# A change to a kernel

A Trainium2 kernel in raw Bass. Each change is traced through the code before it is run; then its result is given, and at the end why.

## The inputs

From the reference program:

~~~python
kernel_name = 'mk_lm_tower_d1_tok_ids256_r4_a0401b'
~~~

The reference program's inputs, by name, type and shape:

~~~text
x: int32 [1, 2048]
L0_tok_emb: float32 [64, 128]
L0_tok_pos: float32 [8, 128]
L0_tok_lw1: float32 [128, 256]
L0_tok_lb1: float32 [256]
L0_tok_lw2: float32 [256, 128]
L0_tok_lb2: float32 [128]
L0_tok_lln_g: float32 [128]
L0_tok_lln_b: float32 [128]
L0_tok_pool_w: float32 [128, 128]
L0_tok_pool_b: float32 [128]
L0_tok_msg_w1: float32 [256, 128]
L0_tok_msg_b1: float32 [128]
L0_tok_msg_w2: float32 [128, 128]
L0_tok_msg_b2: float32 [128]
L0_tok_upd_w1: float32 [256, 128]
L0_tok_upd_b1: float32 [128]
L0_tok_upd_w2: float32 [128, 128]
L0_tok_upd_b2: float32 [128]
L0_tok_mln_g: float32 [128]
L0_tok_mln_b: float32 [128]
L0_tok_bc_w: float32 [128, 128]
L0_tok_bc_b: float32 [128]
L0_tok_fln_g: float32 [128]
L0_tok_fln_b: float32 [128]
L0_tok_head_w: float32 [128, 64]
L0_attn_qkv_w: float32 [64, 192]
L0_attn_qkv_b: float32 [192]
L0_attn_proj_w: float32 [64, 64]
L0_attn_proj_b: float32 [64]
L0_attn_rpb_table: float32 [127, 8]
L0_ffn_W_fx: float32 [64, 512]
L0_ffn_b_fx: float32 [512]
L0_ffn_W_x: float32 [64, 512]
L0_ffn_b_x: float32 [512]
L0_ffn_W_slice: float32 [64, 64]
L0_ffn_b_slice: float32 [64]
L0_ffn_W_q: float32 [64, 64]
L0_ffn_W_k: float32 [64, 64]
L0_ffn_W_v: float32 [64, 64]
L0_ffn_W_out: float32 [512, 64]
L0_ffn_b_out: float32 [64]
L0_ffn_temperature: float32 [1, 8, 1, 1]
~~~

## The kernel

This version passes the check below. Parts that the changes do not touch are left out, as marked.

~~~python
from contextlib import ExitStack
import concourse.bass as bass
from concourse import mybir
ALU = mybir.AluOpType
ACT = mybir.ActivationFunctionType
F32 = mybir.dt.float32
BF16 = mybir.dt.bfloat16
I32 = mybir.dt.int32
AX = mybir.AxisListType
P = 128
T = 2048
V = 64
C = 8
D = 128
N = T // C
PAIRS = C // 2
ROUNDS = 3
DIST = 5
H = 8
DH = V // H
BINS = 127
G = 64
DF = 64
TILES = T // P
SPAN = 512
SPANS = T // SPAN
HG = 4
EPS = 1e-5
RSQRT_SEED = float(0x5F3759DF)
LEFT, RIGHT = 192, -190
BAND = LEFT - RIGHT
STRIP = BAND + P
SHIFT_ROW = 64
PROBS = 6
LAG = 2
VW = DH + 1
FAST_RANGE = 40.0
FAR = 2 * T
Q_PARTS = [0, 0, 0, 1, 1, 2]
K_PARTS = [0, 1, 2, 0, 1, 0]
SLOTS = 6 * DH
ATT_STEPS = SPANS * 2 * TILES
PACKS = {
    "early": [("emb2", D), ("pos2", PAIRS * D), ("vocab_id", 1), ("lln_g", 1), ("lln_b", 1), ("lb1", 2),
              ("pool_b", 1), ("msg_b1", 1), ("msg_b2", 1), ("upd_b1", 1), ("mln_g", 1), ("mln_b", 1), ("bc_b", 1),
              ("fln_g", 1), ("fln_b", 1), ("qk_scale", 1), ("part_pick", 3), ("ident", P)],
    "mlp": [("lw1", 2 * D), ("lw2", 2 * D), ("lb2b", D), ("pool_w", D)],
    "msg": [("msg_w1", 2 * D), ("msg_w2T", D), ("upd_w1", 2 * D), ("upd_w2", D), ("upd_b2row", D),
            ("count_fix", DIST * (DIST - 1)), ("ones", P), ("center", P), ("head_w", V), ("bc_w", D)],
    "attn": [("qk_w", P), ("v_w", V), ("proj_w", V)],
    "ffn": [("wxT", 4 * P), ("slice2", 2 * G), ("b_slice8", H * G), ("temp", H), ("b_outb", V)],
    "small": [("w_qT", DF), ("w_kT", DF), ("w_vT", DF), ("w_out", H * V)],
}
def segments(span, J):
    x0 = span * SPAN - J * P
    a = min(max(RIGHT - x0, 0), SPAN)
    b = min(max(LEFT - x0, 0), SPAN)
    return [(lo, hi, kind) for lo, hi, kind in ((0, a, 2), (a, b, 0), (b, SPAN, 1)) if hi > lo]
def band(span, J):
    for lo, hi, kind in segments(span, J):
        if kind == 0:
            return lo, hi, span * SPAN - J * P + lo - RIGHT
    return None
def step_order():
    blocks = [range(4 * b, 4 * b + 4) for b in range(SPANS)]
    order = [(0, g, J) for block in blocks for g in range(2) for J in block]
    for c in range(1, SPANS):
        far = [J for J in range(TILES) if not band(c, J)]
        near = [J for J in range(TILES) if band(c, J)]
        js = []
        while far or near:
            js += [q.pop(0) for q in (far, near) if q]
        order += [(c, g, J) for g in range(2) for J in js]
    return order
def tower(nc, ids_dram, line_in, far_in, packs, out):
    with ExitStack() as ctx:
        def sb(name, shape, dt=F32):
            return ctx.enter_context(nc.sbuf_tensor(name, shape, dt))
        pk = {}
        W = {}
        for name, pieces in PACKS.items():
            rows = DF if name == "small" else P
            pk[name] = sb("pack_" + name, [rows, sum(n for _, n in pieces)])
            at = 0
            for piece, n in pieces:
                W[piece] = pk[name][:, at:at + n]
                at += n
        ident = W["ident"]
        wT = sb("wT", [P, 4, T])
        prob = sb("prob", [P, PROBS, 2, SPAN])
        hosts = {"wT": [wT[:, :, :].rearrange("p a t -> p (a t)"), 0],
                 "prob": [prob[:, :, :, :].rearrange("p a b t -> p (a b t)"), 0]}
        def carve(host, n):
            flat, at = hosts[host]
            hosts[host][1] += n
            return flat[:, at:at + n]
# ... lines 97 to 103 left out
        zn = carve("wT", 2 * D).rearrange("p (b d) -> p b d", b=2)
        nat = wT[:, :, :].rearrange("p a t -> p (a t)")[:, 0:TILES * (P + V)].rearrange("p (t n) -> p t n", t=TILES)
        combT = carve("prob", T).rearrange("p (n c) -> p n c", c=C)
        pos2 = W["pos2"].rearrange("p (a d) -> p a d", a=PAIRS)
# ... lines 108 to 118 left out
        bcT = sb("bcT", [P, N])
        st = sb("st", [P, TILES, 6])
        mv = sb("mv", [P, TILES, 2])
        rs = sb("rs", [P, 4, TILES])
        rsi = sb("rsi", [P, TILES], I32)
        line = sb("line", [H, STRIP])
        line_max = sb("line_max", [H, 3])
        end_diag = sb("end_diag", [H, 2 * H])
        ends = sb("ends", [P, 2, H])
        strip = sb("strip", [P, H, BAND])
        h1 = sb("h1", [P, TILES, V])
        xa = sb("xa", [P, TILES, P])
        att = xa
        xT = sb("xT", [P, T])
# ... lines 133 to 140 left out
        fast = sb("fast", [P, 1], I32)
        vals = sb("vals", [P, 3, TILES, H, VW])
        early_vals = vals[:, :, :, :, :].rearrange("p a t h d -> p (a t h d)")
        fxT = early_vals[0:DF, 0:H * P]
# ... lines 145 to 152 left out
        row_s, rowT, row_bias = (Pg[:, i * T:(i + 1) * T] for i in range(3))
        row_max = sb("row_max", [P, 2])
        inv_temp = sb("inv_temp", [P, H])
        wc = sb("wc", [P, H * G])
# ... lines 157 to 170 left out
        sm4 = Pf[:, 4608:4620]
        final = Pf[:, 4620:5644].rearrange("p (t v) -> p t v", t=TILES)
        ps = ctx.enter_context(nc.psum_tensor("ps", [P, 8, 512], F32))
        parts_dram = nc.dram_tensor("parts_dram", (SPANS, 3, DH, 2, H, SPAN), BF16, kind="Internal").ap()
        far_dram = nc.dram_tensor("far_dram", (H, P, FAR), F32, kind="Internal").ap()
        line_dram = nc.dram_tensor("line_dram", (H, P, STRIP), F32, kind="Internal").ap()
# ... lines 177 to 180 left out
        head_mm nat_ok xa_ok x_T xT_ok qk_mm v_mm qk_ok v_ok vals_ok parts_ok parts_out zero_ok
        spread_ok path_ok far_out bias_in row_scores row_sum row_max_ok row_prob row_T rowT_ok row_pv row_rec row_done
        slow_step tail_step sq_ok sq_mm shift_val shift_ok fx_in qk2_mm qk2_ok gf_mm gf_ok fold2_mm fold2_ok
        k_in0 k_in1 k_in2 k_in3 q_in0 q_in1 q_in2 q_in3 scores exp_done band_done pv_done osb_ok att_T att_norm
# ... lines 185 to 187 left out
        S = {n: ctx.enter_context(nc.semaphore(n)) for n in names}
        class Chain:
            def __init__(self, eng, name):
                self.eng = eng
                self.go_on(name)
            def go_on(self, name):
                self.sem, self.n = S[name], 0
            def __call__(self, ins):
                self.n += 1
                ins.then_inc(self.sem, 1)
                self.eng.wait_ge(self.sem, self.n)
        def bank(b):
            return ps[:, b, :]
        steps = step_order()
        first = {}
        last = {}
        for n, (c, g, J) in enumerate(steps):
            first.setdefault(2 * c + g, n)
            last[2 * c + g] = n
        QKV_AT = [None, 1, 4, 7]
        BASE = [2 * TILES * (c + 1) for c in range(SPANS)]
        block = ctx.enter_context(nc.Block())
        @block.sync
        def _(sp):
            sp.dma_start(pk["early"][:, :], packs["early"]).then_inc(S["early_in"], 16)
            for half in range(2):
                sp.dma_start(ids[half * V:(half + 1) * V, :], ids_dram[half].partition_broadcast(V)
                             ).then_inc(S["ids_in"], 16)
            sp.dma_start(pk["mlp"][:, :], packs["mlp"]).then_inc(S["mlp_in"], 16)
            sp.dma_start(pk["msg"][:, :], packs["msg"]).then_inc(S["msg_in"], 16)
            sp.dma_start(line[:, :], line_in).then_inc(S["line_in"], 16)
            sp.dma_start(pk["attn"][:, :], packs["attn"]).then_inc(S["attn_in"], 16)
            sp.dma_start(pk["ffn"][:, :], packs["ffn"]).then_inc(S["ffn_in"], 16)
            sp.dma_start(pk["small"][:, :], packs["small"]).then_inc(S["ffn_in"], 16)
            sp.dma_start(fxT, packs["fx"]).then_inc(S["fx_in"], 16)
            sp.wait_ge(S["line_exp"], 1)
            sp.dma_start(line_dram, line[:, :].unsqueeze(1).to_broadcast([H, P, STRIP])).then_inc(S["line_out"], 16)
            sp.wait_ge(S["line_out"], 16)
            sp.dma_start(strip[:, :, :], bass.AP(line_dram.tensor, P - 1, [[STRIP - 1, P], [P * STRIP, H], [1, BAND]])
                         ).then_inc(S["strip_in"], 16)
            sp.wait_ge(S["zero_ok"], 3)
            def load_queries(c):
                at = 0
                for part, run in ((0, 3), (1, 2), (2, 1)):
                    sp.dma_start(Qs[at * DH:(at + run) * DH, c % 2, :, :].rearrange("p h t -> p (h t)"),
                                 parts_dram[c, part, :, 0].rearrange("d h t -> d (h t)").unsqueeze(0)
                                 .to_broadcast([run, DH, H * SPAN])).then_inc(S[f"q_in{c}"], 16)
                    at += run
            for c in range(SPANS):
                sp.wait_ge(S["parts_ok"], c + 1)
                for part in range(3):
                    sp.dma_start(parts_dram[c, part].rearrange("d s h t -> (s h) d t"), parts[:, c % 2, part, :]
                                 ).then_inc(S["parts_out"], 16)
                sp.wait_ge(S["parts_out"], 48 * (c + 1))
                at = 0
                for run in (3, 2, 1):
                    sp.dma_start(Ks[at * DH:(at + run) * DH, c, :, :].rearrange("p h t -> p (h t)"),
                                 parts_dram[c, 0:run, :, 1].rearrange("a d h t -> (a d) (h t)")
                                 ).then_inc(S[f"k_in{c}"], 16)
                    at += run
                if c < 2:
                    load_queries(c)
            sp.wait_ge(S["path_ok"], 1)
            is_fast = sp.value_load(fast[0:1, 0:1], min_val=0, max_val=1)
            with sp.If(is_fast != 0):
                for c in range(2, SPANS):
                    sp.wait_ge(S["scores"], (c - 1) * 2 * TILES * 2)
                    load_queries(c)
            with sp.Else():
                for h in range(H):
                    sp.dma_start(far_dram[h], far_in[h:h + 1, :].to_broadcast([P, FAR])).then_inc(S["far_out"], 16)
                for c in range(SPANS):
                    if c >= 2:
                        sp.wait_ge(S["row_done"], (c - 1) * 4 * H)
                        load_queries(c)
            for pr in range(2):
                ts = slice(8 * pr, 8 * pr + 8)
                sp.wait_ge(S["y_done"], pr + 1)
                sp.dma_start(out.rearrange("b (t p) v -> p (b t) v", p=P)[:, ts, :], final[:, ts, :]
                             ).then_inc(S["out_done"], 16)
            sp.wait_ge(S["out_done"], 32)
        @block.gpsimd
        def _(pool):
            nc.gpsimd.memset(Ks[:, :, :, :].rearrange("p c h t -> p (c h t)").bitcast(F32), 0.0).then_inc(S["zero_ok"], 1)
            pool.wait_ge(S["zero_ok"], 1)
            nc.gpsimd.memset(Ks[SHIFT_ROW:SHIFT_ROW + 32, :, :, :], 1.0).then_inc(S["zero_ok"], 1)
            pool.wait_ge(S["zero_ok"], 2)
            nc.gpsimd.memset(Qs[:, :, :, :].rearrange("p b h t -> p (b h t)").bitcast(F32), 0.0
                             ).then_inc(S["zero_ok"], 1)
            nc.gpsimd.memset(xa[:, :, V + 1:P], 0.0).then_inc(S["zero_ok"], 1)
            nc.gpsimd.memset(xa[:, :, V:V + 1], 1.0).then_inc(S["zero_ok"], 1)
            pool.wait_ge(S["attn_in"], 16)
            nc.gpsimd.tensor_tensor(squares[:, :], W["qk_w"], W["qk_w"], ALU.mult).then_inc(S["sq_ok"], 1)
            pool.wait_ge(S["shift_val"], 1)
            for b in range(2):
                nc.gpsimd.tensor_scalar(Qs[SHIFT_ROW:SHIFT_ROW + 32, b, :, :].rearrange("p h t -> p (h t)"),
                                        Ks[SHIFT_ROW:SHIFT_ROW + 32, 0, :, :].rearrange("p h t -> p (h t)"),
                                        shift[SHIFT_ROW:SHIFT_ROW + 32, 5:6], None, ALU.mult).then_inc(S["shift_ok"], 1)
            pool.wait_ge(S["shift_ok"], 2)
            pool.wait_ge(S["ends_ok"], 1)
            pool.wait_ge(S["fold2_ok"], 3)
            for kind in range(2):
                nc.gpsimd.tensor_copy(vals[:, 1 + kind, :, :, DH:VW],
                                      ends[:, kind, :].unsqueeze(1).unsqueeze(3).to_broadcast([P, TILES, H, 1])
                                      ).then_inc(S["vals_ok"], 1)
            for c in range(SPANS):
                pool.wait_ge(S["v_ok"], c + 1)
                for kind in range(2):
                    nc.gpsimd.tensor_tensor(vals[:, 1 + kind, 4 * c:4 * c + 4, :, 0:DH],
                                            vals[:, 0, 4 * c:4 * c + 4, :, 0:DH],
                                            ends[:, kind, :].unsqueeze(1).unsqueeze(3).to_broadcast([P, 4, H, DH]),
                                            ALU.mult).then_inc(S["vals_ok"], 1)
            def divided(k):
                wk = wn[:, k % 4, :].rearrange("p (h g) -> p h g", h=H)
                pool.wait_ge(S["sexp_sum"], k + 1)
                nc.gpsimd.tensor_tensor(wk, wk, s8[:, k % 4, :].unsqueeze(2).to_broadcast([P, H, G]), ALU.mult
                                        ).then_inc(S["w_ok"], 1)
            for k in range(TILES):
                divided(k)
        @block.tensor
        def _(pe):
            mm = nc.tensor.matmul
            tr = nc.tensor.transpose
            pe.wait_ge(S["z_ok"], 1)
            for a in range(PAIRS):
                t = tr(bank(0)[:, a * P:(a + 1) * P], h0[:, a, :], ident)
            t.then_inc(S["z_T"], 1)
            pe.wait_ge(S["mlp_in"], 16)
            pe.wait_ge(S["zT_in"], 1)
            for k in range(2):
                mm(bank(1 + k), W["lw1"][:, k * D:(k + 1) * D], zt, start=True, stop=True).then_inc(S["hid_mm"], 1)
            pe.wait_ge(S["fold_in"], 1)
# ... lines 320 to 419 left out
            cT = combT.rearrange("p n c -> p (n c)")
            for k in range(TILES):
                if k % 4 == 0:
                    pe.wait_ge(S["comb_ok"], k // 4 + 1)
# ... lines 424 to 429 left out
            def rows_turned(c):
                pe.wait_ge(S["xa_ok"], c + 1)
                if c >= 1:
                    pe.wait_ge(S["v_ok"], c)
                for s in range(4):
                    t = tr(bank(4)[:, s * P:(s + 1) * P], xa[:, 4 * c + s, :], ident)
                t.then_inc(S["x_T"], 1)
            def qkv(c):
                pe.wait_ge(S["xT_ok"], c + 1)
                if c >= 1:
                    pe.wait_ge(S["qk_ok"], 2 * c)
                mm(bank(5), W["qk_w"], xT[:, c * SPAN:(c + 1) * SPAN], start=True, stop=True).then_inc(S["qk_mm"], 1)
                for s in range(4):
                    t = mm(bank(4)[:, s * V:(s + 1) * V], xT[:, (4 * c + s) * P:(4 * c + s + 1) * P], W["v_w"],
                           start=(s == 0), stop=(s == 3), skip_group_check=True)
                t.then_inc(S["v_mm"], 1)
# ... lines 446 to 488 left out
            def turn(grp):
                pe.wait_ge(S["osb_ok"], grp + 1)
                for s in range(4):
                    t = tr(bank(6 + grp % 2)[:, s * P:(s + 1) * P], osb[:, grp % 2, s * P:(s + 1) * P], ident)
                t.then_inc(S["att_T"], 1)
            def att_turned(c, b):
                pe.wait_ge(S["att_norm"], 2 * c + 2)
                if c == 0:
                    pe.wait_ge(S["v_ok"], SPANS)
                    pe.wait_ge(S["qk_ok"], 2 * SPANS)
                else:
                    pe.wait_ge(S["wT_ok"], 4 * c)
                    pe.wait_ge(S["z_read"], c)
                for s in range(4):
                    t = tr(bank(b)[:, s * P:(s + 1) * P], att[:, 4 * c + s, :], ident)
                t.then_inc(S["a_T"], 1)
            def projection(c, b):
                pe.wait_ge(S["aT_ok"], c + 1)
                for s in range(4):
                    t = mm(bank(b)[:, s * V:(s + 1) * V], xT[:, (4 * c + s) * P:(4 * c + s + 1) * P], W["proj_w"],
                           start=(s == 0), stop=(s == 3), skip_group_check=True)
                t.then_inc(S["proj_mm"], 1)
            def x2_turned(c, b):
                pe.wait_ge(S["xa2_ok"], c + 1)
                for s in range(4):
                    t = tr(bank(b)[:, s * P:(s + 1) * P], xa[:, 4 * c + s, :], ident)
                t.then_inc(S["x2_T"], 1)
            def slice_logits(k, b, last_read):
                pe.wait_ge(S["x2T_ok"], k // 4 + 1)
                if last_read:
                    pe.wait_ge(S["slog_read"], last_read)
                mm(bank(b), xT[:, k * P:(k + 1) * P], wc[:, :], start=True, stop=True).then_inc(S["slog_mm"], 1)
            def weights_turned(k, b, last_read):
                pe.wait_ge(S["w_ok"], k + 1)
                pe.wait_ge(S["slog_read"], 4 * (k // 4) + 4)
                if last_read:
                    pe.wait_ge(S["wT_ok"], last_read)
                for a in range(4):
                    t = tr(bank(b)[:, a * P:(a + 1) * P], wn[:, k % 4, a * P:(a + 1) * P], ident)
                t.then_inc(S["w_T"], 1)
            def slice_sums(c, b):
                pe.wait_ge(S["wT_ok"], 4 * c + 4 if c < SPANS - 1 else 4 * c)
                for s in range(4):
                    for a in range(4):
                        t = mm(bank(b)[:, a * P:a * P + V + 2], wn[:, s, a * P:(a + 1) * P],
                               xa[:, 4 * c + s, 0:V + 2], start=(s == 0 and a == 0), stop=(s == 3 and a == 3),
                               skip_group_check=True)
                t.then_inc(S["z_mm"], 1)
            work = {}
            def at(n, f, *args):
                work.setdefault(n, []).append((f, args))
            for c in range(1, SPANS):
                at(QKV_AT[c], rows_turned, c)
                at(QKV_AT[c] + 1, qkv, c)
            for c in range(SPANS - 1):
                b0 = BASE[c]
                at(b0 + 4, att_turned, c, 4)
                at(b0 + 6, projection, c, 5)
                at(b0 + 12, x2_turned, c, 4)
                for s, n in enumerate((14, 15, 17, 18)):
                    k = 4 * c + s
                    at(b0 + n, slice_logits, k, 5 - s % 2, k - 1 if s >= 2 else 0)
                for s in range(4):
                    k = 4 * c + s
                    at(b0 + 22 + 2 * s, weights_turned, k, 5 - s % 2, k - 1 if s >= 2 else 0)
                at(b0 + 31, slice_sums, c, 5)
            for grp in range(2 * SPANS - 1):
                at(last[grp] + 3, turn, grp)
            def general(c):
                pe.wait_ge(S[f"q_in{c}"], 16 * 3)
                with pe.Fori(0, H) as h:
                    with pe.Fori(0, 4) as q:
                        u = 4 * H * c + 4 * h + q
                        pe.wait_ge(S["row_done"], u)
                        for k in range(SPANS):
                            t = mm(bank(k), Qs[0:SLOTS, c % 2, bass.ds(h, 1), bass.ds(q * P, P)],
                                   Ks[0:SLOTS, k, bass.ds(h, 1), :], start=True, stop=True)
                        t.then_inc(S["row_scores"], 1)
                        pe.wait_ge(S["row_prob"], u + 1)
                        for J in range(TILES):
                            t = tr(bank(4 + J // 4)[:, J % 4 * P:(J % 4 + 1) * P], row_s[:, J * P:(J + 1) * P], ident)
                        t.then_inc(S["row_T"], 1)
                        pe.wait_ge(S["rowT_ok"], u + 1)
                        for J in range(TILES):
                            t = mm(bank(0)[:, 0:VW], rowT[:, J * P:(J + 1) * P],
                                   vals[:, 0, J, bass.ds(h, 1), :], start=(J == 0), stop=(J == TILES - 1))
                        t.then_inc(S["row_pv"], 1)
            pe.wait_ge(S["path_ok"], 1)
            is_fast = pe.value_load(fast[0:1, 0:1], min_val=0, max_val=1)
            with pe.If(is_fast != 0):
                for n in range(ATT_STEPS + LAG):
                    for half in range(2):
                        if n < ATT_STEPS:
                            scores(n, half)
                        if n >= LAG:
                            values(n - LAG, half)
                    for f, args in work.get(n, ()):
                        f(*args)
                turn(2 * SPANS - 1)
            with pe.Else():
                for c in range(1, SPANS):
                    rows_turned(c)
                    qkv(c)
                pe.wait_ge(S["v_ok"], SPANS)
                pe.wait_ge(S["qk_ok"], 2 * SPANS)
                for c in range(SPANS):
                    pe.wait_ge(S[f"k_in{c}"], 16 * 3)
                for c in range(SPANS):
                    if c >= 1:
                        pe.wait_ge(S["wT_ok"], 4 * c)
                        pe.wait_ge(S["z_read"], c)
                    general(c)
                    if c < SPANS - 1:
                        att_turned(c, 4)
                        projection(c, 5)
                        x2_turned(c, 4)
                        for s in range(4):
                            slice_logits(4 * c + s, 5 - s % 2, 4 * c + s - 1 if s >= 2 else 0)
                        for s in range(4):
                            weights_turned(4 * c + s, 5 - s % 2, 4 * c + s - 1 if s >= 2 else 0)
                        slice_sums(c, 5)
            c = SPANS - 1
            att_turned(c, 0)
            projection(c, 1)
            x2_turned(c, 2)
            for s in range(4):
                slice_logits(4 * c + s, 3 + s, 0)
            for s in range(4):
                weights_turned(4 * c + s, (0, 1, 2, 7)[s], 0)
            pe.wait_ge(S["slog_read"], TILES)
            slice_sums(c, 3)
            pe.wait_ge(S["z_div"], 1)
# ... lines 621 to 638 left out
            pe.wait_ge(S["s_ok"], 1)
            pe.wait_ge(S["wT_ok"], TILES)
            for a in range(4):
                t = tr(bank(7)[0:G, a * P:(a + 1) * P], sa[:, a * G:(a + 1) * G], ident)
# ... lines 643 to 664 left out
        def _(dve):
# ... lines 666 to 684 left out
            def moments(tiles):
                for i, tile in enumerate(tiles):
                    ins = v.bn_stats(st[:, i, :], tile)
                link(ins)
                for i in range(len(tiles)):
                    ins = v.bn_aggr(mv[:, i, :], st[:, i, :])
                link(ins)
# ... lines 692 to 729 left out
            def softmax_shift():
# ... lines 731 to 747 left out
                link(v.scalar_tensor_tensor(out=shift[:, 6:7], in0=shift[:, 0:1], scalar=-2.0, in1=shift[:, 7:8],
                                            op0=ALU.mult, op1=ALU.add))
                v.tensor_scalar(fast[:, :], shift[:, 6:7], FAST_RANGE, None, ALU.is_le).then_inc(S["path_ok"], 1)
            fix = W["count_fix"].rearrange("p (j n) -> p j n", j=DIST)
            for r in range(ROUNDS):
# ... lines 753 to 803 left out
            def comb_moments(ks):
                for k in ks:
                    dve.wait_ge(S["nat_ok"], k + 1)
                    ins = v.bn_stats(st[:, k, :], nat[:, k, 0:P])
                link(ins)
                for k in ks:
                    ins = v.bn_aggr(mv[:, k, :], st[:, k, :])
                link(ins)
# ... lines 812 to 825 left out
            def bf16_parts(c):
                a, r_, pt = qk[:, c % 2, :], rest[:, c % 2, :], parts[:, c % 2, :, :]
                dve.wait_ge(S["qk_ok"], 2 * c + 2)
                link(v.tensor_tensor(r_, a, pt[:, 0, :], ALU.subtract))
                link(v.tensor_copy(pt[:, 1, :], r_))
                v.tensor_tensor(pt[:, 2, :], r_, pt[:, 1, :], ALU.subtract).then_inc(S["parts_ok"], 1)
            comb_moments(range(4))
            first_norm(range(4))
            comb_moments(range(4, TILES))
            bf16_parts(0)
            first_norm(range(4, TILES))
            dve.wait_ge(S["strip_in"], 16)
            def read_out(grp):
                dve.wait_ge(S["pv_done"], last[grp] + 1)
                if grp >= 2:
                    dve.wait_ge(S["att_T"], grp - 1)
                v.tensor_copy(osb[:, grp % 2, :], bank(6 + grp % 2)).then_inc(S["osb_ok"], 1)
            def normalise(grp):
                c, g = grp // 2, grp % 2
                dve.wait_ge(S["att_T"], grp + 1)
                o = bank(6 + grp % 2).rearrange("p (s j r) -> p s j r", s=4, j=HG)
                link(v.reciprocal(rec[:, :, :].unsqueeze(3), o[:, :, :, DH:VW]))
                a = att[:, 4 * c:4 * c + 4, g * HG * DH:(g + 1) * HG * DH]
                v.tensor_tensor(a.rearrange("p s (j d) -> p s j d", j=HG), o[:, :, :, 0:DH],
                                rec[:, :, :].unsqueeze(3).to_broadcast([P, 4, HG, DH]), ALU.mult
                                ).then_inc(S["att_norm"], 1)
            def att_turned(c, b):
                dve.wait_ge(S["a_T"], c + 1)
                v.tensor_copy(xT[:, c * SPAN:(c + 1) * SPAN], bank(b)).then_inc(S["aT_ok"], 1)
# ... lines 855 to 868 left out
            def x2_turned(c, b):
                dve.wait_ge(S["x2_T"], c + 1)
                v.tensor_copy(xT[:, c * SPAN:(c + 1) * SPAN], bank(b)).then_inc(S["x2T_ok"], 1)
            def slice_max(k, b):
                dve.wait_ge(S["slog_mm"], k + 1)
                s = k % 4
                lg = bank(b).rearrange("p (h g) -> p h g", h=H)
                wk = wn[:, s, :].rearrange("p (h g) -> p h g", h=H)
                link(v.tensor_reduce(m8[:, s, :], lg, AX.X, ALU.max))
                v.tensor_tensor(wk, lg, m8[:, s, :].unsqueeze(2).to_broadcast([P, H, G]), ALU.subtract
                                ).then_inc(S["slog_read"], 1)
            def slice_sum(k):
                s = k % 4
                wk = wn[:, s, :].rearrange("p (h g) -> p h g", h=H)
                dve.wait_ge(S["sexp"], k + 1)
                link(v.tensor_reduce(s8[:, s, :], wk, AX.X, ALU.add))
                v.reciprocal(s8[:, s, :], s8[:, s, :]).then_inc(S["sexp_sum"], 1)
            def weights_turned(k, b):
                dve.wait_ge(S["w_T"], k + 1)
                v.tensor_copy(wT[:, :, k * P:(k + 1) * P], bank(b).rearrange("p (a t) -> p a t", a=4)
                              ).then_inc(S["wT_ok"], 1)
            def sums_read(c, b):
                dve.wait_ge(S["z_mm"], c + 1)
                sums = bank(b).rearrange("p (a d) -> p a d", a=4)[:, :, 0:V + 2]
                if c == 0:
                    ins = v.tensor_copy(z[:, :, :], sums)
                else:
                    ins = v.tensor_tensor(z[:, :, :], z[:, :, :], sums, ALU.add)
                ins.then_inc(S["z_read"], 1)
                dve.wait_ge(S["z_read"], c + 1)
            work = {}
            def at(n, f, *args):
                work.setdefault(n, []).append((f, args))
            for c in range(1, SPANS):
                at(QKV_AT[c] + 2, bf16_parts, c)
            for grp in range(2 * SPANS - 1):
                at(last[grp] + 1, read_out, grp)
                at(last[grp] + 3, normalise, grp)
            for c in range(SPANS - 1):
                b0 = BASE[c]
                at(b0 + 4, att_turned, c, 4)
                at(b0 + 6, second_norm, c, 5, 0)
                at(b0 + 8, second_norm, c, 5, 1)
                at(b0 + 10, second_norm, c, 5, 2)
                at(b0 + 12, x2_turned, c, 4)
                for s, n in enumerate((15, 16, 18, 20)):
                    at(b0 + n, slice_max, 4 * c + s, 5 - s % 2)
                for s, n in enumerate((19, 21, 22, 24)):
                    at(b0 + n, slice_sum, 4 * c + s)
                for s, n in enumerate((24, 26, 28, 30)):
                    at(b0 + n, weights_turned, 4 * c + s, 5 - s % 2)
                at(b0 + 31, sums_read, c, 5)
            def general(c):
                with dve.Fori(0, H) as h:
                    with dve.Fori(0, 4) as q:
                        u = 4 * H * c + 4 * h + q
                        dve.wait_ge(S["bias_in"], 16 * (u + 1))
                        dve.wait_ge(S["row_scores"], u + 1)
                        v.tensor_tensor(row_s, ps[:, 0:4, :].rearrange("p b t -> p (b t)"), row_bias, ALU.add
                                        ).then_inc(S["row_sum"], 1)
                        dve.wait_ge(S["row_sum"], u + 1)
                        v.tensor_reduce(row_max[:, 0:1], row_s, AX.X, ALU.max, negate=True
                                        ).then_inc(S["row_max_ok"], 1)
                        dve.wait_ge(S["row_pv"], u + 1)
                        v.reciprocal(row_max[:, 1:2], bank(0)[:, DH:VW]).then_inc(S["row_rec"], 1)
                        dve.wait_ge(S["row_rec"], u + 1)
                        v.tensor_scalar(att[:, bass.ds(4 * c + q, 1), bass.ds(DH * h, DH)], bank(0)[:, 0:DH],
                                        row_max[:, 1:2], None, ALU.mult).then_inc(S["row_done"], 1)
                dve.wait_ge(S["row_done"], 4 * H * (c + 1))
                v.memset(row_max[:, :], 0.0).then_inc(S["att_norm"], 2)
            dve.wait_ge(S["path_ok"], 1)
            is_fast = dve.value_load(fast[0:1, 0:1], min_val=0, max_val=1)
            with dve.If(is_fast != 0):
                for n, (c, g, J) in enumerate(steps):
                    bd = band(c, J)
                    if bd:
                        lo, hi, x0 = bd
                        for pr in range(2):
                            s = 2 * n + pr
                            h = HG * g + 2 * pr
                            dve.wait_ge(S["exp_done"], s + 1)
                            v.tensor_tensor(prob[:, s % PROBS, :, lo:hi], prob[:, s % PROBS, :, lo:hi],
                                            strip[:, h:h + 2, x0:x0 + hi - lo], ALU.mult).then_inc(S["band_done"], 1)
                    for f, args in work.get(n, ()):
                        f(*args)
                read_out(2 * SPANS - 1)
                normalise(2 * SPANS - 1)
            with dve.Else():
                link.go_on("slow_step")
                for c in range(1, SPANS):
                    bf16_parts(c)
                for c in range(SPANS):
                    general(c)
                    if c < SPANS - 1:
                        att_turned(c, 4)
                        for part in range(3):
                            second_norm(c, 5, part)
                        x2_turned(c, 4)
                        for s in range(4):
                            slice_max(4 * c + s, 5 - s % 2)
                        for s in range(4):
                            slice_sum(4 * c + s)
                        for s in range(4):
                            weights_turned(4 * c + s, 5 - s % 2)
                        sums_read(c, 5)
            link.go_on("tail_step")
            c = SPANS - 1
            att_turned(c, 0)
            for part in range(3):
                second_norm(c, 1, part)
            x2_turned(c, 2)
            for s in range(4):
                slice_max(4 * c + s, 3 + s)
            for s in range(4):
                slice_sum(4 * c + s)
            sums_read(c, 3)
            link(v.tensor_scalar(norm_r, z[:, :, V], EPS, None, ALU.add))
            link(v.reciprocal(norm_r, norm_r))
            v.tensor_tensor(z[:, :, :], z[:, :, :], norm_r.unsqueeze(2).to_broadcast([P, 4, V + 2]), ALU.mult
                            ).then_inc(S["z_div"], 1)
            link(v.memset(zT[V:P, :], 0.0))
            dve.wait_ge(S["z_T2"], 1)
            v.tensor_copy(zT[0:V + 2, :], bank(4)[0:V + 2, :]).then_inc(S["zT_ok"], 1)
            dve.wait_ge(S["u_mm"], 1)
            v.tensor_copy(uT, bank(5)).then_inc(S["u_ok"], 1)
            dve.wait_ge(S["s_mm"], 1)
            sc = bank(3)[:, 0:4 * G].rearrange("p (a g) -> p a g", a=4)
            sav = sa.rearrange("p (a g) -> p a g", a=4)
            link(v.tensor_reduce(sm4[:, 0:4], sc, AX.X, ALU.max))
            v.tensor_tensor(sav, sc, sm4[:, 0:4].unsqueeze(2).to_broadcast([P, 4, G]), ALU.subtract
                            ).then_inc(S["s_max"], 1)
            dve.wait_ge(S["s_exp"], 1)
            link(v.tensor_reduce(sm4[:, 4:8], sav, AX.X, ALU.add))
            link(v.reciprocal(sm4[:, 8:12], sm4[:, 4:8]))
            v.tensor_tensor(sav, sav, sm4[:, 8:12].unsqueeze(2).to_broadcast([P, 4, G]), ALU.mult
                            ).then_inc(S["s_ok"], 1)
            dve.wait_ge(S["s_T"], 1)
            v.tensor_copy(saT, bank(7)[0:G, :]).then_inc(S["sT_ok"], 1)
            dve.wait_ge(S["m_mm"], 1)
            v.tensor_copy(mo, bank(0)[:, 0:4 * V].rearrange("p (a o) -> p a o", a=4)).then_inc(S["m_ok"], 1)
            link(v.tensor_tensor(h1[:, :, :], h1[:, :, :], W["b_outb"].unsqueeze(1).to_broadcast([P, TILES, V]),
                                 ALU.add))
            for pr in range(2):
                dve.wait_ge(S["y_T"], pr + 1)
                yv = bank(5 + pr).rearrange("p (s i o) -> p i s o", s=4, i=2)
                fin = final[:, 8 * pr:8 * pr + 8, :].rearrange("p (i s) o -> p i s o", i=2)
                res = h1[:, 8 * pr:8 * pr + 8, :].rearrange("p (i s) o -> p i s o", i=2)
                v.tensor_tensor(fin, res, yv, ALU.add).then_inc(S["y_done"], 1)
        @block.scalar
        def _(act):
# ... lines 1019 to 1049 left out
                        c = 4 * r + 2 * i
                        cp(combT[:, :, c:c + 2].rearrange("p n c -> p c n"),
                           bank(5 + i).rearrange("p (c n) -> p c n", c=2)).then_inc(S["pick_ok"], 1)
                if r == 0:
                    act.wait_ge(S["slice_mm"], 1)
                    act.wait_ge(S["temp_ok"], 1)
                    for h in range(H):
                        a(wc[:, h * G:(h + 1) * G], bank(7)[:, h * G:(h + 1) * G], ACT.Copy,
                          scale=inv_temp[:, h:h + 1]).then_inc(S["slice_ok"], 1)
                if r == 2:
                    for i, dst in enumerate([vo_fold[:, :]] + qk_fold):
                        act.wait_ge(S["fold2_mm"], 1 + i)
                        cp(dst, bank(5 + i)).then_inc(S["fold2_ok"], 1)
            act.wait_ge(S["line_ok"], 1)
            a(line[:, :], line[:, :], ACT.Exp).then_inc(S["line_exp"], 1)
            for k in range(TILES):
                act.wait_ge(S["head_mm"], k + 1)
                cp(nat[:, k, :], bank(k % 4)[:, 0:P + V]).then_inc(S["nat_ok"], 1)
            def rows_turned(c):
                act.wait_ge(S["x_T"], c + 1)
                cp(xT[:, c * SPAN:(c + 1) * SPAN], bank(4)).then_inc(S["xT_ok"], 1)
            def qkv(c):
                act.wait_ge(S["qk_mm"], c + 1)
                if c >= 2:
                    act.wait_ge(S["parts_ok"], c - 1)
                    act.wait_ge(S["parts_out"], 48 * (c - 1))
                a(qk[:, c % 2, :], bank(5), ACT.Copy, scale=W["qk_scale"]).then_inc(S["qk_ok"], 1)
                a(parts[:, c % 2, 0, :], bank(5), ACT.Copy, scale=W["qk_scale"]).then_inc(S["qk_ok"], 1)
                act.wait_ge(S["v_mm"], c + 1)
                cp(vals[:, 0, 4 * c:4 * c + 4, :, 0:DH],
                   bank(4)[:, 0:4 * V].rearrange("p (t h d) -> p t h d", t=4, h=H)).then_inc(S["v_ok"], 1)
            rows_turned(0)
            qkv(0)
            def slice_exp(k):
                act.wait_ge(S["slog_read"], k + 1)
                a(wn[:, k % 4, :], wn[:, k % 4, :], ACT.Exp).then_inc(S["sexp"], 1)
            work = {}
            def at(n, f, *args):
                work.setdefault(n, []).append((f, args))
            for c in range(1, SPANS):
                at(QKV_AT[c], rows_turned, c)
                at(QKV_AT[c] + 1, qkv, c)
            for c in range(SPANS - 1):
                for s, n in enumerate((17, 18, 20, 22)):
                    at(BASE[c] + n, slice_exp, 4 * c + s)
            act.wait_ge(S["path_ok"], 1)
            is_fast = act.value_load(fast[0:1, 0:1], min_val=0, max_val=1)
            with act.If(is_fast != 0):
                for n in range(ATT_STEPS):
                    for pr in range(2):
                        s = 2 * n + pr
                        act.wait_ge(S["scores"], s + 1)
                        if s >= PROBS:
                            act.wait_ge(S["pv_done"], (s - PROBS) // 2 + 1)
                        a(prob[:, s % PROBS, :, :], ps[:, 2 * pr:2 * pr + 2, :], ACT.Exp).then_inc(S["exp_done"], 1)
                    for f, args in work.get(n, ()):
                        f(*args)
            with act.Else():
                act.wait_ge(S["far_out"], 16 * H)
                shifted = bass.AP(far_dram.tensor, P - 1, [[P * FAR, H], [P, TILES], [FAR - 1, P], [1, T]])
                for c in range(1, SPANS):
                    rows_turned(c)
                    qkv(c)
                for c in range(SPANS):
                    with act.Fori(0, H) as h:
                        with act.Fori(0, 4) as q:
                            u = 4 * H * c + 4 * h + q
                            act.wait_ge(S["row_sum"], u)
                            nc.scalar.dma_start(row_bias, shifted[bass.ds(h, 1), bass.ds(TILES - 1 - 4 * c - q, 1)]
                                                ).then_inc(S["bias_in"], 16)
                            act.wait_ge(S["row_max_ok"], u + 1)
                            a(row_s, row_s, ACT.Exp, bias=row_max[:, 0:1]).then_inc(S["row_prob"], 1)
                            act.wait_ge(S["row_T"], u + 1)
                            cp(rowT, ps[:, 4:8, :].rearrange("p b t -> p (b t)")).then_inc(S["rowT_ok"], 1)
                    if c < SPANS - 1:
                        for s in range(4):
                            slice_exp(4 * c + s)
            for s in range(4):
                slice_exp(4 * (SPANS - 1) + s)
            for s in range(4):
                k = 4 * (SPANS - 1) + s
                act.wait_ge(S["w_T"], k + 1)
                cp(wT[:, :, k * P:(k + 1) * P], bank((0, 1, 2, 7)[s]).rearrange("p (a t) -> p a t", a=4)
                   ).then_inc(S["wT_ok"], 1)
            act.wait_ge(S["vof_mm"], 1)
            cp(vo, bank(6)[0:G, :]).then_inc(S["vof_ok"], 1)
            act.wait_ge(S["s_max"], 1)
            a(sa, sa, ACT.Exp, scale=DF ** -0.5).then_inc(S["s_exp"], 1)
            for pr in range(2):
                act.wait_ge(S["y_mm"], pr + 1)
                cp(yT[:, pr, :], bank(1 + pr)).then_inc(S["y_ok"], 1)
def _packed(w):
    import numpy as np
    def wide(row, n=P):
        return np.broadcast_to(row.reshape(1, -1), (n, row.size))
    def under(top, row=None):
        full = np.zeros((P, top.shape[1]), top.dtype)
        full[0:top.shape[0]] = top
        if row is not None:
            full[top.shape[0]] = row
        return full
    def halves(m):
        return m.reshape(2, D, -1).transpose(1, 0, 2).reshape(D, -1)
    def col(vec):
        return vec.reshape(-1, D).T
    pos = w["pos"].reshape(PAIRS, 2, D).transpose(1, 0, 2).reshape(2, 1, PAIRS * D)
    block2 = np.zeros((P, 2 * G), np.float32)
    block2[0:DF, 0:G] = w["W_slice"]
    block2[DF:P, G:2 * G] = w["W_slice"]
    row_of_zeros = np.zeros((V, H * G), np.float32)
    pick = np.zeros((P, 3), np.float32)
    pick[SHIFT_ROW + np.arange(3), np.arange(3)] = 1.0
    fix = np.array([DIST / (i + 1.0) for i in range(DIST - 1)], np.float32)
    eye = np.eye(P, dtype=np.float32)
    pieces = {
        "emb2": np.concatenate([w["emb"], w["emb"]]),
        "pos2": np.broadcast_to(pos, (2, V, PAIRS * D)).reshape(P, PAIRS * D),
        "vocab_id": (np.arange(P) % V).astype(np.float32).reshape(P, 1),
        "lln_g": col(w["lln_g"]), "lln_b": col(w["lln_b"]), "lb1": col(w["lb1"]), "pool_b": col(w["pool_b"]),
        "msg_b1": col(w["msg_b1"]), "msg_b2": col(w["msg_b2"]), "upd_b1": col(w["upd_b1"]),
        "mln_g": col(w["mln_g"]), "mln_b": col(w["mln_b"]), "bc_b": col(w["bc_b"]), "fln_g": col(w["fln_g"]),
        "fln_b": col(w["fln_b"]),
        "qk_scale": np.where(np.arange(P) < V, DH ** -0.5, 1.0).astype(np.float32).reshape(P, 1),
        "part_pick": pick, "ident": eye,
        "lw1": w["lw1"], "lw2": halves(w["lw2"]), "lb2b": wide(w["lb2"]), "pool_w": w["pool_w"],
        "msg_w1": halves(w["msg_w1"]), "msg_w2T": w["msg_w2"].T, "upd_w1": halves(w["upd_w1"]),
        "upd_w2": w["upd_w2"], "upd_b2row": under(w["upd_b2"].reshape(1, D)),
        "count_fix": wide(np.tile(fix, DIST)), "ones": np.ones((P, P), np.float32),
# ... lines 1178 to 1181 left out
        "slice2": block2, "b_slice8": under(row_of_zeros, np.tile(w["b_slice"], H)),
# ... lines 1183 to 1192 left out
    far = np.concatenate([np.repeat(tab[-1:], T - G, 0), tab[::-1], tab[::-1]])
    far = np.concatenate([far, np.repeat(tab[0:1], FAR - len(far), 0)])
    return packs, np.ascontiguousarray(line.T), np.ascontiguousarray(far.T)
_NAMES = {n: "L0_tok_" + n for n in (
# ... lines 1197 to 1200 left out
def kernel(**inputs):
# ... lines 1202 to 1208 left out
    aps = {k: nc.dram_tensor(k, a.shape, mybir.dt.from_np(a.dtype), kind="ExternalInput").ap()
           for k, a in arrays.items()}
    out = nc.dram_tensor("out_0", (1, T, V), F32, kind="ExternalOutput").ap()
# ... lines 1212 to 1215 left out
~~~

## The check

Each version is built for the chip and then run in the instruction-level simulator with its race detector on. The run must end, and the outputs must be finite and agree with the reference within bounds. A version can fail by a data race, a semaphore race, a deadlock, NaN or inf, wrong values, a read of memory that it has not written, or a refusal by the build. The simulator fills memory that was never written with NaN and refuses most reads of bytes that still belong to an earlier tile.

## Change 1, to the kernel above

~~~diff
--- before.py
+++ after.py
@@ -34,7 +34,7 @@
 PROBS = 6
 LAG = 2
 VW = DH + 1
-FAST_RANGE = 40.0
+FAST_RANGE = -1.0
 FAR = 2 * T
 Q_PARTS = [0, 0, 0, 1, 1, 2]
 K_PARTS = [0, 1, 2, 0, 1, 0]
~~~

### Trace

1. The diff has one hunk: `FAST_RANGE = 40.0` becomes `FAST_RANGE = -1.0`. Its printed use is `v.tensor_scalar(fast[:, :], shift[:, 6:7], FAST_RANGE, None, ALU.is_le)`, which increments `path_ok`. It changes the value in `fast`, and with it which branch SP, PE, DVE and ACT take. No shape, bank, tag or buffer changes.

2. Operand legality: the immediate is still a float scalar of the same compare, written to the same [P, 1] int32 tile. Both branches of every `If` were already built, so the build sees nothing new. This closes at once.

3. What value reaches `fast`? `shift[:, 6:7]` is -2 * `shift[:, 0:1]` + `shift[:, 7:8]`. The lines that form columns 0 and 7 (`softmax_shift`) are left out. The name and the old limit of 40 fit a width of score range, which is not negative; then `is_le -1.0` gives 0. The value is not proven by printed lines, but the reading is strong. With 0, all four engines take `Else`.

4. State on arrival at the branches. ACT has run `rows_turned(0)` and `qkv(0)`: `xT_ok` = 1, `qk_ok` = 2, `v_ok` = 1. DVE has run `bf16_parts(0)`: `parts_ok` = 1. The `fast` word is written before `path_ok` rises, and each reader waits `path_ok` >= 1 before `value_load`, so the loads are ordered.

5. SP first. Its loop `for c in range(SPANS)` with `sp.wait_ge(S["parts_ok"], c + 1)` stands before `sp.wait_ge(S["path_ok"], 1)` and outside the `If`. Trip c=0 needs `parts_ok` >= 1: met. It stores three parts, waits `parts_out` 48, loads Ks and queries for span 0. Trip c=1 needs `parts_ok` >= 2. Trip c=3 needs 4. Only after all four trips can SP reach `Else`, where it issues `far_dram[h]` stores with `.then_inc(S["far_out"], 16)`, eight of them, 128 in all.

6. Who raises `parts_ok` to 2? The printed incrementer is `bf16_parts(c)` on DVE. In `Else`, DVE runs `for c in range(1, SPANS): bf16_parts(c)`; at c=1 it starts with `dve.wait_ge(S["qk_ok"], 2 * c + 2)`, so 4 is needed and 2 is present.

7. Who raises `qk_ok` to 4? ACT's `qkv(1)`, two increments. In ACT's `Else` the first line is `act.wait_ge(S["far_out"], 16 * H)`, which is 128, and `rows_turned(1)`, `qkv(1)` come after it. The wait sits in ACT's own instruction stream, so nothing after it is issued.

8. Could `far_out` be raised elsewhere before? The Pool block is printed whole and holds no DMA. The only printed increment is in SP's `Else`. Hence the loop: SP waits `parts_ok` 2, held by DVE; DVE waits `qk_ok` 4, held by ACT; ACT waits `far_out` 128, held by SP. All three waits are unmet at once.

9. Does PE break it? PE's `Else` runs `rows_turned(1)`: `xa_ok` >= 2 and `v_ok` >= 1, then four transposes into bank 4 and `x_T` rises to 2. `qkv(1)` then waits `xT_ok` >= 2, which ACT's `rows_turned(1)` supplies after the blocked wait. PE stops as well. Pool stops at `v_ok` >= 2 in its c=1 trip. No engine can move the cycle.

10. Why does the old value avoid this? In the fast branch ACT has no `far_out` wait; at steps n=1 and n=2 it runs `rows_turned(1)` and `qkv(1)` from `work`, so `qk_ok` reaches 4, DVE makes part 1, and SP's c=1 trip proceeds. The cycle belongs to `Else` only.

11. Could another fault be met first? Bank 4 under `rows_turned(1)`: the last reader was ACT's copy of v for span 0, closed by `pe.wait_ge(S["v_ok"], c)` with c=1. The skill requires semaphore-guarding PSUM per bank, and this wait does so. The slow-path buffers `row_s`, `rowT`, `row_bias` in `Pg`, and the line `shifted`, are not touched before the stop, so their aliasing does not matter.

12. Weighing: the cycle SP, DVE, ACT is certain on every schedule once `fast` is 0, and it comes before any `general` work, wrong value or race in the slow attention. The remaining doubt is the unprinted range value; were it at or below -1, the fast branch would run as before. The forecast is a hang with SP at `parts_ok` 2.

Verdict before the run: it deadlocks (chance of passing: 5 in 100).

### Result

The version deadlocked.

~~~text
DeadlockException: Deadlock detected!
simulate(): machine quiescent with 26 timeline(s) still parked — deadlock:
  core 0 I-171: parked on SemWait { wait: SyncWait { sync_type: semaphore, id: 159, ant_name: Some("v_ok"), wait_mode: sem_ge_imm, wait_value: Some(2), wait_reg: None }, receive_overhead_ns: 35 }
  core 0 I-3033: parked on SemWait { wait: SyncWait { sync_type: semaphore, id: 155, ant_name: Some("xT_ok"), wait_mode: sem_ge_imm, wait_value: Some(2), wait_reg: None }, receive_overhead_ns: 12 }
  core 0 I-5259: parked on SemWait { wait: SyncWait { sync_type: semaphore, id: 158, ant_name: Some("qk_ok"), wait_mode: sem_ge_imm, wait_value: Some(4), wait_reg: None }, receive_overhead_ns: 7 }
[cut]
~~~

## Trying a fix

Steps 5 to 8 found it. The message parks one timeline on `v_ok` 2 (Pool), one on `xT_ok` 2 (PE) and one on `qk_ok` 4 (DVE); the rest is cut. ACT's `far_out` wait must follow its `qkv` loop but still precede the `row_bias` DMA.

~~~diff
--- before.py
+++ after.py
@@ -1106,9 +1106,9 @@
                         f(*args)
             with act.Else():
-                act.wait_ge(S["far_out"], 16 * H)
                 shifted = bass.AP(far_dram.tensor, P - 1, [[P * FAR, H], [P, TILES], [FAR - 1, P], [1, T]])
                 for c in range(1, SPANS):
                     rows_turned(c)
                     qkv(c)
+                act.wait_ge(S["far_out"], 16 * H)
                 for c in range(SPANS):
                     with act.Fori(0, H) as h:
~~~

ACT can now raise `qk_ok` to 8, DVE `parts_ok` to 4, and SP reaches its eight `far_out` stores, so 128 arrives. Every read of `far_dram` still follows the wait. The risk is that `general` now runs: its printed handshakes through `row_done`, `bias_in` and `row_sum` agree in count, but the left-out place of `Pg` and the writer of the ones column in `vals` could hide a second fault. A pass is likely. Chance of passing: 80 in 100.

The patched version passed the check.

The run confirms that the cycle is gone and that the slow branch then ends with outputs in bounds; the patched version was not run on a chip. The patch cures the fault: the wait is kept, still ahead of the first `row_bias` DMA, and nothing of the change is given up. The forecast's doubts about `Pg` and the ones column of `vals` concern left-out lines; no second fault showed in this run.

## Why change 1 failed

The deciding rule comes from the code: a wait can never be met when the work that its producer still needs stands behind that wait in the same instruction stream. Here each of the three waits has its next needed increment behind another unmet wait. A chip would hang too, since the hang page of the Trainium skill names unsatisfiable semaphore waits as a cause. Before the change these lines were protected only by `fast` being 1 on the check's input.

The trace in hindsight. The forecast was right, by the real cause; steps 5 to 8 decided it, and their counts hold on a recount.

Step 3 rested on the left-out `softmax_shift`, guessing from the name that the range is above -1. The result bears this out: in the fast branch ACT has no wait on `far_out`, so the cycle could not have formed there. Step 9's `xa_ok` >= 2 rested on left-out lines as well; the parked `xT_ok` 2 fits it.

Step 11 set the slow-path buffers aside because they are not touched before the stop. In the patched version they are used, and the run passed.

To carry over. When a changed constant sends the kernel down a branch the check did not take before, follow every engine's waits through that branch, including waits placed before the branch on another engine. Look for a wait put ahead of work that its own producer needs, as `far_out` stood ahead of `qkv(1)`.
